# A change to a kernel

A Trainium2 kernel in raw Bass. Each change is traced through the code before it is run; then its result is given, and at the end why.

## The inputs

From the reference program:

~~~python
kernel_name = 'mk_adaln_ffn_d2_seqx_r8_3db213'
~~~

The reference program's inputs, by name, type and shape:

~~~text
x: float32 [128, 32, 256]
itok_B_0_7: int32 [128]
fside_8xS_0: float32 [8, 32]
itok_B_0_6: int32 [128]
L0_cond_weights: float32 [8, 32, 32]
L0_ffn_gate_w: float32 [8, 256]
L0_ffn_w1: float32 [8, 176, 256]
L0_ffn_w2: float32 [8, 256, 176]
L0_ffn_w3: float32 [8, 176, 256]
L0_ffn_sw1: float32 [352, 256]
L0_ffn_sw2: float32 [256, 352]
L0_ffn_sw3: float32 [352, 256]
L1_cond_W: float32 [256, 256]
L1_cond_A: float32 [8, 16, 256]
L1_cond_Bm: float32 [8, 256, 16]
L1_cond_scalings: float32 [8]
L1_ffn_w_gating: float32 [2, 256, 1024]
L1_ffn_w_linear: float32 [1024, 256]
~~~

## The kernel

This version passes the check below. Parts that the changes do not touch are left out, as marked.

~~~python
from contextlib import ExitStack
import numpy as np
import concourse.bass as bass
from concourse import mybir
F32 = mybir.dt.float32
F32R = mybir.dt.float32r
BF16 = mybir.dt.bfloat16
F16 = mybir.dt.float16
F8 = mybir.dt.float8e4
I32 = mybir.dt.int32
ALU = mybir.AluOpType
ACT = mybir.ActivationFunctionType
AX = mybir.AxisListType
P = 128
BATCH, CH, D = 128, 32, 256
TOK = BATCH * CH
TILES = TOK // P
GT = 4
GTOK = GT * P
GROUPS = TILES // GT
BPT = P // CH
E, INNER = 8, 176
SHARED = 2 * INNER
# ... lines 24 to 26 left out
SCH = [(0, SC), (SC, SC), (2 * SC, SHARED - 2 * SC)]
KC = D // P
HID = 1024
HC = HID // P
# ... lines 31 to 45 stand in the diff
C_PACK = C_J + P
C_TOKEN = C_PACK + SLOT_TILES
C_COLS = C_TOKEN + TILES
# ... lines 49 to 51 left out
def adaln_ffn(nc, subjects, adapters, consts, table, rows, x, gate, sw13, sw2, rw13, rw2, l1w, scal, wgate, wlin, out, kept, slots_out):
# ... lines 53 to 57 left out
    with ctx:
        base = [(nc.sbuf_base + 63) // 64 * 64]
        def at(name, shape, dt, place=None):
            place = base if place is None else place
            size = int(np.prod(shape[1:])) * mybir.dt.size(dt)
            t = nc.alloc_sbuf_tensor_at(name, shape, dt, offset=place[0])
            place[0] += (size + 63) // 64 * 64
            return t
# ... lines 66 to 69 left out
        cst = at("cst", [P, C_COLS], F32)
        xres = at("xres", [P, TILES, D], F32)
        prob = at("prob", [P, 2, TILES], F32)
# ... lines 73 to 75 left out
        tword = at("tword", [1, WORDS], I32)
        early = [base[0]]
        tabr = at("tabr", [P, TROW, E], F32, early)
        hot = at("hot", [P, TILES, E], F32, early)
# ... lines 80 to 97 left out
        w13raw = at("w13raw", [P, E, KC * SHARED], F32, [after_routed - 8 * 2 * D * E - 4 * KC * SHARED * E])
        w2raw = at("w2raw", [P, E, 2 * D], F32, [after_routed - 4 * 2 * D * E])
        xt_at = base[0]
# ... lines 101 to 108 stand in the diff
        top = [top_at]
        sw13h = at("sw13h", [P, KC, 2 * SHARED], F32R, top)
        sw13l = at("sw13l", [P, KC, 2 * SHARED], F32R, top)
        sw2h = at("sw2h", [SC, 3, D], F32R, top)
        sw2l = at("sw2l", [SC, 3, D], F32R, top)
        pr = [xt_at]
# ... lines 115 to 125 left out
        assert pr[0] <= rings_at + 40 * GTOK, (pr[0], rings_at)
        pr = [rings_at + 40 * GTOK]
        yr = at("yr", [P, 2, 2 * D], F32, pr)
        after_rings = pr[0]
        pc = [after_rings]
        l1h = at("l1h", [P, 4, D], F32R, pc)
        l1l = at("l1l", [P, 4, D], F32R, pc)
# ... lines 133 to 141 stand in the diff
        def xtr_of(g):
# ... lines 143 to 148 stand in the diff
        ps_ = [hidden_at]
        hidden_s = hidden("", ps_)
        assert ps_[0] <= routing_at, (ps_[0], routing_at)
        pl = [rings_at]
# ... lines 153 to 159 stand in the diff
        r3 = at("r3", [P, TILES, E], F32, pq)
        oh1 = at("oh1", [P, TILES, E], F32, pq)
        oh2 = at("oh2", [P, TILES, E], F32, pq)
        upto = at("upto", [P, E, TILES], BF16, pq)
        s1 = at("s1", [P, TILES], F32, pq)
        s2 = at("s2", [P, TILES], F32, pq)
        s3 = at("s3", [P, 2, TILES], F32, pq)
        segm = at("segm", [P, E, TILES], BF16, [pq[0]])
        n1 = at("n1", [P, E], I32, pq)
        n2 = at("n2", [P, E], I32, pq)
        nt = at("nt", [P, E], F32, pq)
        nn = at("nn", [P, E, E], F32, pq)
        start = at("start", [P, E], F32, pq)
        end = at("end", [P, E], F32, pq)
        lowb = at("lowb", [P, P], BF16, pq)
        onesb = at("onesb", [P, P], BF16, pq)
# ... lines 176 to 195 stand in the diff
        xm = at("xm", [P, 2, GT, D], F32, q)
        xmh = at("xmh", [P, KC, GTOK], F32R, q)
        xml = at("xml", [P, KC, GTOK], F32R, q)
        xaf = at("xaf", [P, GTOK], F32, q)
        xah = at("xah", [P, GTOK], F32R, q)
        xal = at("xal", [P, GTOK], F32R, q)
        h8 = at("h8", [P, 2, KC, GTOK], F8, q)
# ... lines 203 to 210 left out
        S = {}
        def s(name):
            if name not in S:
                S[name] = sem(name)
            return S[name]
# ... lines 216 to 222 stand in the diff
                     "comb_a comb_done xm_T xm_hi xm_split xa_done xa_m xa_hi xa_split H_done h8_ready "
                     "gate_done up2_done gel_ready ff1_ready act_ready act8_ready down_done ob_ready fin_ready last0 last1").split():
            s(name)
        x_first = [sem(f"x_first{h}") for h in range(2)]
        x_in = [sem(f"x_in{g}") for g in range(GROUPS)]
        w_in = [sem(f"w_in{g}") for g in range(GROUPS)]
        rw_in = [sem(f"rw_in{k}") for k in range(2)]
        kept_early = sem("kept_early")
        kept_late = sem("kept_late")
# ... lines 232 to 244 left out
        def _(sp):
            sp.dma_start(subj[:, :], subjects).then_inc(s("subj_in"), 16)
            sp.dma_start(tabr[:, :, :].rearrange("p j e -> p (j e)"), table).then_inc(s("table_in"), 16)
            for h in range(2):
                sp.dma_start(xres[:, 2 * h:2 * h + 2, :], x_t[0][:, 2 * h:2 * h + 2, :]).then_inc(x_first[h], 16)
            for g in range(1, GROUPS):
                sp.dma_start(xres[:, g * GT:(g + 1) * GT, :], x_t[g]).then_inc(x_in[g], 16)
            sp.dma_start(swst[:, :], sw13).then_inc(s("sw_in"), 16)
            sp.dma_start(sw2st[:, :], sw2).then_inc(s("sw_in"), 16)
            sp.wait_ge(s("sw_in"), 32)
            for e in (0, E // 2):
                for raw, src in ((w13raw, rw13), (w2raw, rw2)):
                    sp.dma_start(raw[:, e:e + E // 2, :].rearrange("p a f -> p (a f)"),
                                 src[:, e:e + E // 2, :].rearrange("p a f -> p (a f)")).then_inc(rw_in[e // (E // 2)], 16)
            for g in range(GROUPS):
# ... lines 260 to 265 stand in the diff
                if p >= 2:
                    sp.wait_ge(s("w_cast"), p - 1)
                for st, src, cols in ((wgst, wgate, WG_COLS), (wlst, wlin, WL_COLS)):
                    sp.dma_start(st[:, p * cols:(p + 1) * cols], src[:, p * cols:(p + 1) * cols]).then_inc(st_in[p % 2], 16)
            for i in range(PAIRS):
                if i % 2 == 0 and i // 2 < W_STEPS:
                    load_step(i // 2)
                sp.wait_ge(s("y_kept"), i + 1)
                sp.dma_start(slots_out_t[i], yr[:, i % 2].rearrange("p (j f) -> p j f", j=2)).then_inc(y_out[i % 2], 16)
            for k in range(2):
                sp.wait_ge(y_out[k], 16 * PAIRS // 2)
            sp.sem_inc(s("y_stored"), 1)
            for g in range(GROUPS - 1):
                sp.wait_ge(s("fin_ready"), g * 2 + 2)
                sp.dma_start(out_t[g], fin[:, g % 2]).then_inc(o_out[g % 2], 16)
            for h, ready in ((0, "last0"), (1, "last1")):
                sp.wait_ge(s(ready), 1)
                sp.dma_start(out_t[GROUPS - 1][:, 2 * h:2 * h + 2, :], fin[:, 1, 2 * h:2 * h + 2, :]).then_inc(o_out[1], 16)
            sp.wait_ge(o_out[0], 16 * GROUPS // 2)
            sp.wait_ge(o_out[1], 16 * GROUPS // 2 + 16)
        @block.gpsimd
        def _(pool):
# ... lines 288 to 292 left out
            for t in range(PICKED * GT, TILES):
                pool.indirect_dma_start(out=wrow[:, t, :], out_offset=None, in_=rows,
                                        in_offset=bass.IndirectOffsetOnAxis(rowi[:, t:t + 1], 0)).then_inc(w_in[t // GT], 16)
            for e in range(POOL_WEIGHTS):
                pool.wait_ge(s("rw_hi"), e + 1)
                for raw, hi, lo in ((w13raw, w13h, w13l), (w2raw, w2h, w2l)):
# ... lines 299 to 307 stand in the diff
            pool.wait_ge(kept_early, 16 * (GROUPS - 2))
            pool.wait_ge(kept_late, 16 * 2)
            for i in range(PAIRS):
# ... lines 311 to 342 left out
        def _(act):
            act.dma_start(cst[:, C_BLK:C_PACK], consts[:, C_BLK:C_PACK]).then_inc(s("const_in"), 16)
            act.dma_start(cst[:, 0:C_BLK], consts[:, 0:C_BLK]).then_inc(s("shapes_in"), 16)
            act.dma_start(gatew[:, :, :], gate).then_inc(s("gate_in"), 16)
            act.dma_start(cst[:, C_PACK:C_COLS], consts[:, C_PACK:C_COLS]).then_inc(s("shapes_in"), 16)
            act.dma_start(scl[:, :], scal).then_inc(s("gate_in"), 16)
            act.dma_start(idi[:, :], adapters.partition_broadcast(P)).then_inc(s("ids_in"), 16)
            def conditioned(i):
                for j in range(GT):
# ... lines 352 to 362 stand in the diff
            act.wait_ge(s("sw_in"), 32)
            for k in range(KC):
                act.activation(sw13h[:, k, :], swst[:, k * 2 * SHARED:(k + 1) * 2 * SHARED], ACT.Copy).then_inc(s("sw_hi"), 1)
# ... lines 366 to 374 stand in the diff
                    act.wait_ge(s("g_done"), i * 3 + c + 1)
                    if c >= 2:
                        act.wait_ge(s("h_ready"), i * 3 + c - 1)
                    act.activation(sil[0:rows, b, :], bank[b][0:rows, :], ACT.Silu).then_inc(s("sil_ready"), 1)
                    act.wait_ge(s("h_ready"), i * 3 + c + 1)
                    if c == 0 and not first:
                        act.wait_ge(s("z_done"), i * 2)
                    act.activation(hsh[0:rows, c, :], hsf[0:rows, b, :], ACT.Copy).then_inc(s("hh_ready"), 1)
            def routed_weight_hi(i):
                act.activation(w13h[:, i, :], w13raw[:, i, :], ACT.Copy)
                act.activation(w2h[:, i, :], w2raw[:, i, :], ACT.Copy).then_inc(s("rw_hi"), 1)
            act.wait_ge(rw_in[0], 32)
            act.wait_ge(s("sw_split"), KC + 1)
            act.wait_ge(s("xt_ready"), TILES)
            routed_weight_hi(0)
            routed_weight_hi(1)
            act.wait_ge(s("m_sub"), 1)
# ... lines 392 to 408 stand in the diff
            def routed_silu(i):
                for j in range(2):
                    act.wait_ge(s("up_done"), 2 * i + j + 1)
                    act.activation(silr[:, j, :], bank[j][:, 0:INNER], ACT.Silu).then_inc(s("silr_ready"), 1)
            def routed_h_hi(i):
                act.wait_ge(s("hr_T"), i + 1)
                act.activation(hrh[:, :, :, :].rearrange("p a b c -> p (a b c)"), bank[4][:, :], ACT.Copy).then_inc(s("hr_hi"), 1)
            def routed_y(i, k, first=False):
# ... lines 417 to 419 left out
                act.activation(yr[:, k, :], bank[5 + k][:, :], ACT.Copy).then_inc(s("y_kept"), 1)
# ... lines 421 to 428 left out
            def second_hi(q):
                act.wait_ge(s("l1_in"), 16)
                act.activation(l1h[:, q, :], l1st[:, q, :], ACT.Copy).then_inc(s("l1_hi"), 1)
# ... lines 432 to 443 left out
            def x_hi(g, first=False):
# ... lines 445 to 447 left out
                for c in range(KC):
                    act.activation(xmh[:, c, :], bank[4 + c][:, :], ACT.Copy).then_inc(s("xm_hi"), 1)
            def xa_hi(g):
                act.wait_ge(s("xa_m"), g + 1)
                act.activation(xah[:, :], xaf[:, :], ACT.Copy).then_inc(s("xa_hi"), 1)
            def gelu(g, c, first=False):
# ... lines 454 to 459 left out
                act.activation(ff1[:, b, :], bank[2 + b][:, :], ACT.Copy).then_inc(s("ff1_ready"), 1)
            def down_out(g, h, first=False):
# ... lines 462 to 464 left out
                act.activation(ob[:, 2 * h:2 * h + 2, :].rearrange("p a b -> p (a b)"), bank[6 + h][:, :],
                               ACT.Copy).then_inc(s("ob_ready"), 1)
# ... lines 467 to 482 left out
        def _(dve):
            links = [0]
            def link(ins):
                links[0] += 1
                ins.then_inc(s("c_link"), 1)
                dve.wait_ge(s("c_link"), links[0])
# ... lines 489 to 503 left out
            def block_diagonal(t0, t1):
# ... lines 505 to 509 left out
                dve.tensor_tensor(
                    bd[:, i % 2, t0 % GT:t0 % GT + n], wrow[:, t0:t1, 0:CH].unsqueeze(2).broadcast_to([P, n, BPT, CH]),
                    cst[:, C_BLK:C_BLK + BPT].unsqueeze(1).unsqueeze(3).broadcast_to([P, n, BPT, CH]), ALU.mult
                    ).then_inc(s("bd_ready"), 1)
            def keep_xT(i):
                for h in range(2):
                    dve.wait_ge(s("T_done"), i * 2 + h + 1)
                    dve.tensor_copy(xT_of(i)[:, :, 2 * h * P:(2 * h + 2) * P].rearrange("p c (j q) -> p j c q", j=2),
# ... lines 518 to 525 stand in the diff
                select_rows(2 * h, 2 * h + 2)
                block_diagonal(2 * h, 2 * h + 2)
            select_rows(GT, 2 * GT)
# ... lines 529 to 532 left out
            def shared_weight_lo(k):
                dve.wait_ge(s("sw_hi"), k + 1)
                if k < KC:
                    dve.tensor_tensor(sw13l[:, k, :], swst[:, k * 2 * SHARED:(k + 1) * 2 * SHARED],
                                      sw13h[:, k, :].bitcast(F32), ALU.subtract).then_inc(s("sw_split"), 1)
# ... lines 538 to 541 left out
            for i in range(1, GROUPS - 2):
# ... lines 543 to 547 left out
                if i == 3:
                    dve.wait_ge(s("gate_in"), 32)
                    dve.wait_ge(s("ids_in"), 16)
                    dve.tensor_scalar(amask[:, :], idi[:, :], cst[:, C_ADAPTER:C_ADAPTER + 1], scl[:, 0:1],
                                      ALU.is_equal, ALU.mult)
                block_diagonal((i + 2) * GT, (i + 3) * GT)
                if i >= 4:
                    shared_weight_lo(i - 4)
            keep_xT(GROUPS - 2)
# ... lines 557 to 562 stand in the diff
                    hidden_lo(i, c, buffers)
            def hidden_mul(i, c, buffers=hidden_s):
                sil, hsf, _, _ = buffers
                rows, b = SCH[c][1], c % 2
                dve.wait_ge(s("sil_ready"), i * 3 + c + 1)
                dve.wait_ge(s("u_done"), i * 3 + c + 1)
                dve.tensor_tensor(hsf[0:rows, b, :], sil[0:rows, b, :], bank[2 + b][0:rows, :],
                                  ALU.mult).then_inc(s("h_ready"), 1)
            def hidden_lo(i, c, buffers=hidden_s):
                _, hsf, hsh, hsl = buffers
                rows, b = SCH[c][1], c % 2
                dve.wait_ge(s("hh_ready"), i * 3 + c + 1)
                dve.tensor_tensor(hsl[0:rows, c, :], hsf[0:rows, b, :], hsh[0:rows, c, :].bitcast(F32),
                                  ALU.subtract).then_inc(s("hs_split"), 1)
            def add_shared(i, halves=range(2)):
                for h in halves:
                    dve.wait_ge(s("z_done"), i * 2 + h + 1)
                    rows = xres[:, bass.ds(i * GT + 2 * h, 2), :].rearrange("p a b -> p (a b)")
                    dve.tensor_tensor(rows, rows, bank[6 + h][:, :], ALU.add).then_inc(s("z_added"), 1)
            def routed_weight_lo(i):
                dve.wait_ge(s("rw_hi"), i + 1)
                for raw, hi, lo in ((w13raw, w13h, w13l), (w2raw, w2h, w2l)):
                    ins = dve.tensor_tensor(lo[:, i, :], raw[:, i, :], hi[:, i, :].bitcast(F32), ALU.subtract)
                ins.then_inc(s("rw_split"), 1)
            def over_e(v):
                return v.unsqueeze(2).broadcast_to([P, TILES, E])
            desc = cst[:, C_DESC:C_DESC + E].unsqueeze(1).broadcast_to([P, TILES, E])
            logit = bank[5][:, 0:TILES * E].rearrange("p (t e) -> p t e", t=TILES)
# ... lines 591 to 617 stand in the diff
            link(dve.tensor_copy(nt[:, :], n2[:, :]))
            link(dve.tensor_tensor(nn[:, :, :], nt[:, :].unsqueeze(1).broadcast_to([P, E, E]),
# ... lines 620 to 692 stand in the diff
                                  ALU.subtract).then_inc(s("xr_split"), 1)
            def routed_mul(i):
                for j in range(2):
                    dve.wait_ge(s("silr_ready"), 2 * i + j + 1)
                    dve.tensor_tensor(hr[:, j, 0:P], silr[:, j, 0:P], bank[j][:, INNER:INNER + P], ALU.mult)
                    dve.tensor_tensor(hr[:, j, P:2 * P].rearrange("p (a b) -> p a b", a=2)[:, :, 0:REST],
                                      silr[:, j, P:INNER].unsqueeze(1).broadcast_to([P, 2, REST]),
                                      bank[j][:, INNER + P:2 * INNER].unsqueeze(1).broadcast_to([P, 2, REST]),
                                      ALU.mult).then_inc(s("hr_ready"), 1)
            def routed_h_lo(i):
# ... lines 703 to 706 left out
                dve.tensor_tensor(hrh[low, :, 1, :], of_tile[low, :, 1, :], hrh[low, :, 1, :].bitcast(F32),
                                  ALU.subtract).then_inc(s("hr_split"), 1)
            dve.wait_ge(s("hs_split"), EARLY * 3)
# ... lines 710 to 742 left out
            def combine_a(g, k, j):
                dve.scalar_tensor_tensor(ga[:, k, j, :], ga[:, k, j, :], prob[:, 0, bass.ds(g * GT + j, 1)],
                                         xres[:, bass.ds(g * GT + j, 1), :].rearrange("p a b -> p (a b)"),
                                         ALU.mult, ALU.add).then_inc(s("comb_a"), 1)
            def combine_b(g, k, j):
                dve.wait_ge(s("comb_a"), g * GT + j + 1)
                dve.scalar_tensor_tensor(xm[:, k, j, :], gb[:, k, j, :], prob[:, 1, bass.ds(g * GT + j, 1)],
                                         ga[:, k, j, :], ALU.mult, ALU.add).then_inc(s("comb_done"), 1)
            def gathered(g, k):
                dve.wait_ge(yg_in[k], g * 64 + 64 * k)
            def x_lo(g):
                for c in range(KC):
                    dve.wait_ge(s("xm_hi"), g * KC + c + 1)
                    dve.tensor_tensor(xml[:, c, :], bank[4 + c][:, :], xmh[:, c, :].bitcast(F32),
                                      ALU.subtract).then_inc(s("xm_split"), 1)
            def xa_mask(g):
                nb = GT * BPT
                dve.wait_ge(s("xa_done"), g + 1)
                dve.tensor_tensor(xaf[:, :].rearrange("p (b c) -> p b c", b=nb), bank[4][:, :].rearrange("p (b c) -> p b c", b=nb),
                                  amask[:, bass.ds(g * nb, nb)].unsqueeze(2).broadcast_to([P, nb, CH]),
                                  ALU.mult).then_inc(s("xa_m"), 1)
            def xa_lo(g):
                dve.wait_ge(s("xa_hi"), g + 1)
                dve.tensor_tensor(xal[:, :], xaf[:, :], xah[:, :].bitcast(F32), ALU.subtract).then_inc(s("xa_split"), 1)
# ... lines 767 to 771 left out
            def gated(g, c, first):
# ... lines 773 to 780 left out
                dve.tensor_tensor(actb[:, c % 4, :], gel[:, b, :], ff1[:, b, :], ALU.mult).then_inc(s("act_ready"), 1)
# ... lines 782 to 835 left out
            for h in range(2):
                dve.wait_ge(s("ob_ready"), 2 * GROUPS - 1 + h)
                if h == 0:
                    dve.wait_ge(o_out[1], 16 * (GROUPS // 2 - 1))
# ... lines 840 to 844 left out
        def _(pe):
# ... lines 846 to 862 left out
            def transpose_xt(i, first=False):
                for h in range(2):
# ... lines 865 to 867 left out
                    for j in range(2 * h, 2 * h + 2):
                        for c in range(KC):
                            col = ((j - 2 * h) * KC + c) * P
                            ins = pe.transpose(bank[6 + h][:, col:col + P], xtr_of(i)[:, j, c * P:(c + 1) * P], ident)
                    ins.then_inc(s("T_done"), 1)
            def router(i):
                pe.wait_ge(s("xtT_ready"), i * 2 + 2)
                for j in range(GT):
                    col = (i * GT + j) * E
# ... lines 877 to 879 left out
                ins.then_inc(s("logit_psum"), 1)
# ... lines 881 to 894 left out
            def ranks():
                pe.wait_ge(s("r_ob"), 1)
                pe.matmul(bank[4][:, 0:TILES * E], lowb[:, :], ohb[:, :, :].rearrange("p e t -> p (e t)"),
                          start=True, stop=False, skip_group_check=True)
                pe.wait_ge(s("c_prep"), 3)
                pe.matmul(bank[4][:, 0:TILES * E], onesb[:, :], upto[:, :, :].rearrange("p e t -> p (e t)"),
                          start=False, stop=False, skip_group_check=True)
                pe.matmul(bank[4][:, TILES * E:TILES * E + E], onesb[:, :], upto[:, :, TILES - 1:TILES].rearrange("p e t -> p (e t)"),
                          start=False, stop=True, skip_group_check=True).then_inc(s("r_rank"), 1)
# ... lines 904 to 910 stand in the diff
                if c1 == ENTRIES:
                    ins.then_inc(s("r_listed"), 1)
            def shared_up(i, first=False, parts=range(6)):
                if parts[0] == 0:
                    pe.wait_ge(s("xs_split"), i + 1)
                for part in parts:
                    c, factor = part // 2, part % 2
                    r0, rows = SCH[c]
                    if c >= 2 or not first:
                        pe.wait_ge(s("h_ready" if factor else "sil_ready"), i * 3 + (c - 1 if c >= 2 else 0))
# ... lines 921 to 927 stand in the diff
                if not first and chunks[0] == 0:
                    pe.wait_ge(s("z_added"), i * 2)
                for c in chunks:
                    rows = SCH[c][1]
                    pe.wait_ge(s("hs_split"), i * 3 + c + 1)
                    for j in range(GT):
                        ins = three(bank[6 + j // 2][:, (j % 2) * D:(j % 2 + 1) * D],
                                    hsh[0:rows, c, j * P:(j + 1) * P], hsl[0:rows, c, j * P:(j + 1) * P],
                                    sw2h[0:rows, c, :], sw2l[0:rows, c, :], c == 0 and j % 2 == 0, c == 2)
                        if c == 2 and j % 2 == 1:
                            ins.then_inc(s("z_done"), 1)
            pe.wait_ge(s("sw_split"), KC + 1)
            shared_up(0, True, parts=[0])
            router(GROUPS - 2)
            shared_up(0, True, parts=[1])
# ... lines 943 to 954 stand in the diff
            listed(ENTRIES // 2, ENTRIES)
            shared_up(EARLY - 1, parts=range(4, 6))
            shared_down(EARLY - 1, chunks=range(2))
            def routed_T(i, k, first=False):
# ... lines 959 to 961 left out
                for j in range(2):
                    for c in range(KC):
                        col = (j * KC + c) * P
# ... lines 965 to 977 left out
            def routed_hT(i, first=False):
# ... lines 979 to 981 left out
                for j in range(2):
                    for c in range(2):
                        col = (j * 2 + c) * P
                        ins = pe.transpose(bank[4][:, col:col + P], hr[:, j, c * P:(c + 1) * P], ident)
                ins.then_inc(s("hr_T"), 1)
            def routed_down(i, k, experts, first=False):
# ... lines 988 to 990 left out
                elif i == 1:
                    pe.wait_ge(s("z_added"), 2 * EARLY)
                for j in range(2):
# ... lines 994 to 996 left out
                    both = w2h[0:LO_AT + REST, bass.ds(experts[j], 1), D:2 * D].rearrange("p a f -> p (a f)")
                    rest = w2l[0:LO_AT + REST, bass.ds(experts[j], 1), D:2 * D].rearrange("p a f -> p (a f)")
                    pe.matmul(dst, hrh[0:LO_AT + REST, j, 1, :], rest, start=False, stop=False, skip_group_check=True)
# ... lines 1000 to 1006 stand in the diff
            experts = experts_of(0)
            pe.wait_ge(s("h_ready"), EARLY * 3)
            routed_T(0, 0, True)
            shared_down(EARLY - 1, chunks=[2])
            routed_T(1, 1, True)
            pe.wait_ge(s("rw_split"), E - POOL_WEIGHTS)
            pe.wait_ge(s("rw_split_pool"), POOL_WEIGHTS)
# ... lines 1014 to 1065 left out
            def ffn_down(g, half, first, chunks=range(HC)):
                if chunks[0] == 0:
                    if not first:
                        pe.wait_ge(s("ob_ready"), g * 2)
                    elif half == 0:
                        pe.wait_ge(s("z_added"), 2 * GROUPS)
                last = g == GROUPS - 1
                if not last:
                    pe.wait_ge(s("act8_ready"), g * HC + (chunks[-1] + 1 if half == 0 else HC))
# ... lines 1075 to 1116 left out
def _constants():
    c = np.zeros((P, C_COLS), np.float32)
    p = np.arange(P)
    c[:, C_ID:C_ID + P] = np.eye(P)
    c[:, C_LOW:C_LOW + P] = p[:, None] < p[None, :]
    c[:, C_BLK:C_BLK + BPT] = (p // CH)[:, None] == np.arange(BPT)[None]
    c[:, C_CHAN] = p % CH
    c[:, C_ADAPTER] = p // 16
    c[:, C_DESC:C_DESC + E] = E - np.arange(E)
# ... lines 1126 to 1132 stand in the diff
    a = a.reshape(*a.shape[:-2], k, parts, a.shape[-1])
    return np.moveaxis(a, -2, 0)
def kernel(x, itok_B_0_7, fside_8xS_0, itok_B_0_6, L0_cond_weights, L0_ffn_gate_w, L0_ffn_w1, L0_ffn_w2, L0_ffn_w3,
# ... lines 1136 to 1141 left out
    for c, (r0, rows) in enumerate(SCH):
# ... lines 1143 to 1146 left out
    for at in (0, LO_AT):
# ... lines 1148 to 1151 left out
    ins = {
# ... lines 1153 to 1155 left out
        "table": np.tile(table.transpose(1, 2, 0).reshape(CH, TROW * E), (BPT, 1)),
# ... lines 1157 to 1180 left out
~~~

## The check

Each version is built for the chip and then run in the instruction-level simulator with its race detector on. The run must end, and the outputs must be finite and agree with the reference within bounds. A version can fail by a data race, a semaphore race, a deadlock, NaN or inf, wrong values, a read of memory that it has not written, or a refusal by the build. The simulator fills memory that was never written with NaN and refuses most reads of bytes that still belong to an earlier tile.

## Change 1, to the kernel above

~~~diff
--- before.py
+++ after.py
@@ -31,15 +31,15 @@
 SLOT_TILES = 2 * TILES + E
 PAIRS = SLOT_TILES // 2
 WORDS = SLOT_TILES // 8
-SHIFT = 15
 W_STEPS = PAIRS // 2 - 2
 WG_COLS = KC * 2 * HID // W_STEPS
 WL_COLS = HC * D // W_STEPS
 L1_PARTS = 4
 EARLY = GROUPS - 2
 ENTRIES = 2 * TILES
-FIRST_LANES = 28
-POOL_WEIGHTS = 4
+FIRST_LANES = 36
+POOL_WEIGHTS = 3
+POOL_PLACES = 40
 PICKED = 3
 TROW = CH + 1
 C_ID, C_LOW, C_BLK, C_CHAN, C_ADAPTER, _, C_DESC, C_EXCL, C_J = 0, 128, 256, 260, 261, 262, 264, 272, 336
@@ -101,8 +101,9 @@
         xtT = at("xtT", [P, GROUPS - 1, KC, GTOK], F32)
         pf = [xt_at]
         places = at("places", [P, ENTRIES, SLOT_TILES], F16, pf)
-        lanes_first = at("lanes_first", [P, FIRST_LANES, P], F16, pf)
+        lanes_rest = at("lanes_rest", [P, ENTRIES - FIRST_LANES, P], F16, pf)
         assert pf[0] <= xt_at + 16 * KC * GTOK, pf
+        xtL = at("xtL", [P, GROUPS - 2, KC, GTOK], F32R, [xt_at])
         rings_at = base[0]
         hidden_at = rings_at + 4 * GT * D
         top_at = (nc.sbuf_usable_end - 8 * (KC * 2 * SHARED + 3 * D)) // 64 * 64
@@ -133,9 +134,9 @@
         wg8 = at("wg8", [P, KC, 2, HID], F8, pc)
         wl8 = at("wl8", [P, HC, D], F8, pc)
         px = [pc[0]]
+        xtL_last = at("xtL_last", [P, KC, GTOK], F32R, [px[0]])
         xtT_last = at("xtT_last", [P, KC, GTOK], F32, px)
-        xsh = at("xsh", [P, KC, GTOK], F32R, px)
-        xsl = at("xsl", [P, KC, GTOK], F32R, px)
+        xsh = at("xsh", [P, 2, KC, GTOK], F32R, px)
         assert px[0] <= top_at, (px[0], top_at)
         xtr = at("xtr", [P, GROUPS - 1, GT, D], F32, [rings_at])
         routing_at = rings_at + 4 * (GROUPS - 1) * GT * D
@@ -143,6 +144,10 @@
             return xtr[:, g] if g < GROUPS - 1 else xtr_last[:, :, :]
         def xT_of(g):
             return xtT[:, g] if g < GROUPS - 1 else xtT_last[:, :, :]
+        def x_hi_of(i):
+            return xsh[:, i % 2 if i <= EARLY else 0]
+        def x_lo_of(i):
+            return xtL[:, i] if i < EARLY else xsh[:, 1] if i == EARLY else xtL_last[:, :, :]
         def hidden(name, place):
             return (at("sil" + name, [SC, 2, GTOK], F32, place), at("hsf" + name, [SC, 2, GTOK], F32, place),
                     at("hsh" + name, [SC, 3, GTOK], F32R, place), at("hsl" + name, [SC, 3, GTOK], F32R, place))
@@ -153,7 +158,7 @@
         hidden_late = hidden("_late", pl)
         assert pl[0] <= rings_at + 40 * GTOK, (pl[0], rings_at)
         pq = [routing_at]
-        lanes_rest = at("lanes_rest", [P, ENTRIES - FIRST_LANES, P], F16, [routing_at])
+        lanes_first = at("lanes_first", [P, FIRST_LANES, P], F16, [routing_at])
         te_at = [pq[0]]
         r1 = at("r1", [P, TILES, E], F32, pq)
         r2 = at("r2", [P, TILES, E], F32, pq)
@@ -176,20 +181,16 @@
         ohb = at("ohb", [P, E, TILES], BF16, pq)
         lanei = at("lanei", [P, ENTRIES], I32, pq)
         placei = at("placei", [P, ENTRIES], I32, pq)
-        pq = [max(pq[0], routing_at + 2 * P * (ENTRIES - FIRST_LANES))]
+        pq = [max(pq[0], routing_at + 2 * P * FIRST_LANES)]
         seq = at("seq", [P, P], F16, pq)
         lanef = at("lanef", [P, ENTRIES], F16, pq)
         placef = at("placef", [P, ENTRIES], F32, pq)
+        placeh = at("placeh", [P, ENTRIES], F16, pq)
         assert pq[0] <= pc[0], (pq[0], pc[0])
         te1 = at("te1", [1, SLOT_TILES, E], F32, te_at)
         te2 = at("te2", [1, SLOT_TILES], F32, te_at)
         te3 = at("te3", [1, SLOT_TILES], F32, te_at)
-        low5 = at("low5", [1, WORDS], F32, te_at)
-        high3 = at("high3", [1, WORDS], F32, te_at)
-        next2 = at("next2", [1, WORDS], F32, te_at)
-        lowi = at("lowi", [1, WORDS], I32, te_at)
-        highi = at("highi", [1, WORDS], I32, te_at)
-        highs = at("highs", [1, WORDS], I32, te_at)
+        words = at("words", [1, WORDS], F32, te_at)
         q = [after_routed - 8 * (KC * SHARED * E + 2 * D * E)]
         ga = at("ga", [P, 2, GT, D], F32, q)
         gb = at("gb", [P, 2, GT, D], F32, q)
@@ -216,7 +217,7 @@
         for name in ("ids_in subj_in table_in const_in shapes_in gate_in sw_in hot_ready rowi_ready rows_ready c_link c_prep bd_ready "
                      "cond_done xt_ready T_done xtT_ready logit_psum "
                      "m_sub m_exp r_ob r_rank r_digits r_lanes r_places r_listed r_perm r_expert sw_hi sw_split "
-                     "xs_hi xs_split g_done u_done sil_ready h_ready hh_ready hs_split z_done z_added "
+                     "r_equal r_scaled xs_hi xs_split g_done u_done sil_ready h_ready hh_ready hs_split z_done z_added "
                      "rw_hi rw_split rw_split_pool "
                      "xr_T xr_hi xr_split up_done silr_ready hr_ready hr_T hr_hi hr_split y_done y_kept "
                      "l1_in l1_hi w_cast l1_ready y_stored "
@@ -260,6 +261,7 @@
                 sp.wait_ge(s("xt_ready"), g * GT + GT)
                 sp.dma_start(kept_t[g], xtr_of(g)).then_inc(kept_early if g < GROUPS - 2 else kept_late, 16)
             sp.wait_ge(s("r_perm"), 1)
+            sp.wait_ge(s("u_done"), EARLY * 3)
             sp.wait_ge(s("xs_split"), EARLY + 1)
             sp.dma_start(l1st[:, :, :], l1w).then_inc(s("l1_in"), 16)
             def load_step(p):
@@ -299,9 +301,10 @@
                     ins = pool.tensor_tensor(lo[:, e, :], raw[:, e, :], hi[:, e, :].bitcast(F32), ALU.subtract)
                 ins.then_inc(s("rw_split_pool"), 1)
             pool.wait_ge(s("r_digits"), 1)
-            pool.wait_ge(s("xs_split"), 3)
-            for c in range(ENTRIES):
+            for c in range(POOL_PLACES):
                 t = c % TILES
+                if c % 28 == 0:
+                    pool.wait_ge(s("u_done"), (c // 28 + 1) * 3)
                 pool.tensor_scalar(places[:, c, :], cst[:, C_J:C_J + SLOT_TILES], placef[:, c:c + 1],
                                    cst[:, C_TOKEN + t:C_TOKEN + t + 1], ALU.is_equal, ALU.mult).then_inc(s("r_places"), 1)
             pool.wait_ge(s("r_perm"), 1)
@@ -352,11 +355,11 @@
                     act.wait_ge(s("cond_done"), i * GT + j // 2 * 2 + 2)
                     act.activation(xtr_of(i)[:, j, :], bank[COND[i % 2][j // 2]][:, (j % 2) * D:(j % 2 + 1) * D], ACT.Identity,
                                    bias=wrow[:, i * GT + j, CH:CH + 1]).then_inc(s("xt_ready"), 1)
-            def shared_x_hi(i, first=False):
+            def shared_x_hi(i):
                 act.wait_ge(s("xtT_ready"), i * 2 + 2)
-                if not first:
-                    act.wait_ge(s("u_done"), i * 3)
-                act.activation(xsh[:, :, :].rearrange("p a b -> p (a b)"), xT_of(i)[:, :, :].rearrange("p a b -> p (a b)"),
+                if i >= 2:
+                    act.wait_ge(s("u_done"), (i - 1 if i <= EARLY else i) * 3)
+                act.activation(x_hi_of(i).rearrange("p a b -> p (a b)"), xT_of(i)[:, :, :].rearrange("p a b -> p (a b)"),
                                ACT.Copy).then_inc(s("xs_hi"), 1)
             for g in range(4):
                 conditioned(g)
@@ -366,9 +369,10 @@
                 conditioned(4 + k)
             act.activation(sw2h[:, :, :].rearrange("p a b -> p (a b)"), sw2st[:, :], ACT.Copy).then_inc(s("sw_hi"), 1)
             conditioned(6)
-            shared_x_hi(0, True)
+            shared_x_hi(0)
             conditioned(7)
-            def shared_act(i, buffers=hidden_s, first=False):
+            shared_x_hi(1)
+            def shared_act(i, buffers=hidden_s, first=False, between=()):
                 sil, hsf, hsh, _ = buffers
                 for c, (_, rows) in enumerate(SCH):
                     b = c % 2
@@ -392,17 +396,31 @@
             act.activation(r2[:, :, :], r1[:, :, :], ACT.Exp).then_inc(s("m_exp"), 1)
             act.wait_ge(kept_early, 16 * (GROUPS - 2))
             shared_act(0, first=True)
-            shared_x_hi(1)
+            shared_x_hi(2)
             routed_weight_hi(2)
+            act.wait_ge(kept_late, 16 * 2)
+            act.wait_ge(rw_in[1], 32)
+            shared_act(1)
+            shared_x_hi(3)
             routed_weight_hi(3)
-            for i in range(1, EARLY):
-                shared_act(i)
-                shared_x_hi(i + 1)
-                if i == 1:
-                    act.wait_ge(kept_late, 16 * 2)
-                    act.wait_ge(rw_in[1], 32)
-                if i + 3 < E:
-                    routed_weight_hi(i + 3)
+            routed_weight_hi(4)
+            shared_act(2)
+            shared_x_hi(4)
+            routed_weight_hi(5)
+            routed_weight_hi(6)
+            shared_act(3)
+            shared_x_hi(5)
+            routed_weight_hi(7)
+            def token_places(c0, c1):
+                for c in range(c0, c1):
+                    t = c % TILES
+                    act.wait_ge(s("r_equal"), c - POOL_PLACES + 1)
+                    act.activation(places[:, c, :], places[:, c, :], ACT.Copy, scale=cst[:, C_TOKEN + t:C_TOKEN + t + 1]
+                                   ).then_inc(s("r_scaled"), 1)
+            token_places(POOL_PLACES, ENTRIES)
+            shared_act(4)
+            shared_x_hi(6)
+            shared_act(5)
             def routed_x_hi(i, k):
                 act.wait_ge(s("xr_T"), i + 1)
                 act.activation(xgh[:, k, :], bank[2 + k][:, :], ACT.Copy).then_inc(s("xr_hi"), 1)
@@ -518,8 +536,12 @@
                                     bank[6 + h][:, :].rearrange("p (j c q) -> p j c q", j=2, c=KC)).then_inc(s("xtT_ready"), 1)
             def shared_x_lo(i):
                 dve.wait_ge(s("xs_hi"), i + 1)
-                dve.tensor_tensor(xsl[:, :, :].rearrange("p a b -> p (a b)"), xT_of(i)[:, :, :].rearrange("p a b -> p (a b)"),
-                                  xsh[:, :, :].bitcast(F32).rearrange("p a b -> p (a b)"), ALU.subtract).then_inc(s("xs_split"), 1)
+                if i == EARLY:
+                    dve.wait_ge(s("u_done"), EARLY * 3)
+                elif i <= 1:
+                    dve.wait_ge(s("logit_psum"), i + 1)
+                dve.tensor_tensor(x_lo_of(i).rearrange("p a b -> p (a b)"), xT_of(i)[:, :, :].rearrange("p a b -> p (a b)"),
+                                  x_hi_of(i).bitcast(F32).rearrange("p a b -> p (a b)"), ALU.subtract).then_inc(s("xs_split"), 1)
             dve.wait_ge(s("table_in"), 16)
             dve.wait_ge(s("hot_ready"), 1)
             for h in range(2):
@@ -557,6 +579,7 @@
             shared_weight_lo(2)
             shared_x_lo(0)
             keep_xT(GROUPS - 1)
+            shared_x_lo(1)
             def shared_mul(i, chunks=range(3), buffers=hidden_s):
                 for c in chunks:
                     hidden_mul(i, c, buffers)
@@ -591,27 +614,34 @@
             dve.wait_ge(s("logit_psum"), GROUPS)
             link(dve.tensor_reduce(s1[:, :], logit, AX.X, ALU.max))
             dve.tensor_tensor(r1[:, :, :], logit, over_e(s1[:, :]), ALU.subtract).then_inc(s("m_sub"), 1)
+            hidden_mul(0, 0)
             dve.wait_ge(s("m_exp"), 1)
             link(dve.tensor_reduce(s2[:, :], r2[:, :, :], AX.X, ALU.add))
             link(dve.reciprocal(s1[:, :], s2[:, :]))
             link(dve.tensor_tensor(r3[:, :, :], r2[:, :, :], over_e(s1[:, :]), ALU.mult))
-            def pick(scores, hot, top, tmp, near):
+            hidden_lo(0, 0)
+            def pick_top(scores, top, tmp):
                 link(dve.tensor_reduce(top, scores, AX.X, ALU.max))
                 link(dve.tensor_tensor(tmp, scores, over_e(top), ALU.is_equal))
+            def pick_first(hot, tmp, near):
                 link(dve.tensor_tensor(tmp, tmp, desc, ALU.mult))
                 link(dve.tensor_reduce(near, tmp, AX.X, ALU.max))
                 link(dve.tensor_tensor(hot, tmp, over_e(near), ALU.is_equal))
-            pick(r3[:, :, :], oh1[:, :, :], prob[:, 0, :], r1[:, :, :], s1[:, :])
-            shared_mul(0, [0])
+            pick_top(r3[:, :, :], prob[:, 0, :], r1[:, :, :])
+            pick_first(oh1[:, :, :], r1[:, :, :], s1[:, :])
+            hidden_mul(0, 1)
             link(dve.scalar_tensor_tensor(r2[:, :, :], oh1[:, :, :], -2.0, r3[:, :, :], ALU.mult, ALU.add))
-            pick(r2[:, :, :], oh2[:, :, :], prob[:, 1, :], r1[:, :, :], s1[:, :])
-            shared_mul(0, [1])
+            pick_top(r2[:, :, :], prob[:, 1, :], r1[:, :, :])
+            hidden_lo(0, 1)
+            pick_first(oh2[:, :, :], r1[:, :, :], s1[:, :])
+            hidden_mul(0, 2)
             link(dve.tensor_tensor(ohb[:, :, :].rearrange("p e t -> p t e"), oh1[:, :, :], oh2[:, :, :], ALU.add))
             dve.wait_ge(s("c_prep"), 3)
             dve.tensor_tensor_scan(upto[:, :, :].rearrange("p e t -> p (e t)"), segm[:, :, :].rearrange("p e t -> p (e t)"),
                                    ohb[:, :, :].rearrange("p e t -> p (e t)"), 0.0, ALU.mult, ALU.add).then_inc(s("r_ob"), 1)
-            shared_mul(0, [2])
-            shared_x_lo(1)
+            hidden_lo(0, 2)
+            shared_x_lo(2)
+            hidden_mul(1, 0)
             dve.wait_ge(s("r_rank"), 1)
             link(dve.tensor_scalar(n1[:, :], bank[4][:, TILES * E:TILES * E + E], float(P - 1), None, ALU.add))
             link(dve.tensor_scalar(n2[:, :], n1[:, :], 7, None, ALU.arith_shift_right))
@@ -620,73 +650,92 @@
                                    cst[:, C_EXCL:C_EXCL + E * E].rearrange("p (a b) -> p a b", a=E), ALU.mult))
             link(dve.tensor_reduce(start[:, :], nn[:, :, :], AX.X, ALU.add))
             dve.tensor_tensor(end[:, :], start[:, :], nt[:, :], ALU.add)
+            hidden_lo(1, 0)
+            add_shared(0)
             link(dve.scalar_tensor_tensor(r3[:, :, :], start[:, :].unsqueeze(1).broadcast_to([P, TILES, E]), float(P),
                                           bank[4][:, 0:TILES * E].rearrange("p (e t) -> p t e", t=TILES), ALU.mult, ALU.add))
             dve.tensor_tensor(r1[:, :, :], r3[:, :, :], oh1[:, :, :], ALU.mult)
+            hidden_mul(1, 1)
             link(dve.tensor_tensor(r2[:, :, :], r3[:, :, :], oh2[:, :, :], ALU.mult))
             dve.tensor_reduce(s3[:, 0, :], r1[:, :, :], AX.X, ALU.add)
+            hidden_lo(1, 1)
             link(dve.tensor_reduce(s3[:, 1, :], r2[:, :, :], AX.X, ALU.add))
             link(dve.tensor_copy(slot[:, :, :], s3[:, :, :]))
             flat = slot[:, :, :].rearrange("p k t -> p (k t)")
-            dve.tensor_scalar(lanei[:, :], flat, P - 1, None, ALU.bitwise_and)
             link(dve.tensor_scalar(placei[:, :], flat, 7, None, ALU.arith_shift_right))
             dve.tensor_copy(placef[:, :], placei[:, :]).then_inc(s("r_digits"), 1)
+            hidden_mul(1, 2)
+            link(dve.tensor_scalar(lanei[:, :], flat, P - 1, None, ALU.bitwise_and))
             dve.tensor_copy(lanef[:, :], lanei[:, :])
-            add_shared(0)
-            shared_mul(1, [0, 1])
-            link(dve.tensor_tensor(te1[:, :, :], cst[0:1, C_J:C_J + SLOT_TILES].unsqueeze(2).broadcast_to([1, SLOT_TILES, E]),
-                                   end[0:1, :].unsqueeze(1).broadcast_to([1, SLOT_TILES, E]), ALU.is_ge))
-            link(dve.tensor_reduce(te2[:, :], te1[:, :, :], AX.X, ALU.add))
-            link(dve.tensor_scalar(te3[:, :], te2[:, :], float(E - 1), None, ALU.min))
-            link(dve.tensor_tensor(te2[:, :], te3[:, :], cst[0:1, C_PACK:C_PACK + SLOT_TILES], ALU.mult))
-            by_word = te2[:, :].rearrange("p (q m) -> p q m", m=8)
-            dve.tensor_reduce(low5[:, :], by_word[:, :, 0:5], AX.X, ALU.add)
-            dve.tensor_reduce(high3[:, :], by_word[:, :, 5:8], AX.X, ALU.add)
-            link(dve.tensor_reduce(next2[:, :], by_word[:, :, 0:2], AX.X, ALU.add))
-            dve.tensor_copy(lowi[:, :], low5[:, :])
-            dve.tensor_copy(highi[:, WORDS - 1:WORDS], high3[:, WORDS - 1:WORDS])
-            link(dve.scalar_tensor_tensor(highi[:, 0:WORDS - 1], next2[:, 1:WORDS], float(E ** 3), high3[:, 0:WORDS - 1],
-                                          ALU.mult, ALU.add))
-            link(dve.tensor_scalar(highs[:, :], highi[:, :], SHIFT, None, ALU.logical_shift_left))
-            link(dve.tensor_tensor(tword[:, :], highs[:, :], lowi[:, :], ALU.bitwise_or))
-            dve.sem_inc(s("r_expert"), 1)
-            shared_mul(1, [2])
-            shared_x_lo(2)
-            add_shared(1)
+            hidden_lo(1, 2)
+            shared_x_lo(3)
             def one_hot_lanes(c0, c1):
                 dst = lanes_first[:, c0:c1, :] if c1 <= FIRST_LANES else lanes_rest[:, c0 - FIRST_LANES:c1 - FIRST_LANES, :]
                 dve.tensor_tensor(dst, seq[:, :].unsqueeze(1).broadcast_to([P, c1 - c0, P]),
                                   lanef[:, c0:c1].unsqueeze(2).broadcast_to([P, c1 - c0, P]), ALU.is_equal
                                   ).then_inc(s("r_lanes"), c1 - c0)
-            shared_mul(2)
-            shared_x_lo(3)
-            add_shared(2)
-            dve.wait_ge(s("xs_split"), 4)
-            one_hot_lanes(0, 14)
-            shared_mul(3, [0])
-            one_hot_lanes(14, 28)
-            shared_mul(3, [1])
-            one_hot_lanes(28, 40)
-            shared_mul(3, [2])
+            def one_hot_places(c0, c1):
+                dve.tensor_tensor(places[:, c0:c1, :], seq[:, 0:SLOT_TILES].unsqueeze(1).broadcast_to([P, c1 - c0, SLOT_TILES]),
+                                  placeh[:, c0:c1].unsqueeze(2).broadcast_to([P, c1 - c0, SLOT_TILES]), ALU.is_equal
+                                  ).then_inc(s("r_equal"), c1 - c0)
+            hidden_mul(2, 0)
+            add_shared(1)
+            hidden_lo(2, 0)
+            link(dve.tensor_tensor(te1[:, :, :], cst[0:1, C_J:C_J + SLOT_TILES].unsqueeze(2).broadcast_to([1, SLOT_TILES, E]),
+                                   end[0:1, :].unsqueeze(1).broadcast_to([1, SLOT_TILES, E]), ALU.is_ge))
+            link(dve.tensor_reduce(te2[:, :], te1[:, :, :], AX.X, ALU.add))
+            hidden_mul(2, 1)
+            link(dve.tensor_scalar(te3[:, :], te2[:, :], float(E - 1), None, ALU.min))
+            link(dve.tensor_tensor(te2[:, :], te3[:, :], cst[0:1, C_PACK:C_PACK + SLOT_TILES], ALU.mult))
+            link(dve.tensor_reduce(words[:, :], te2[:, :].rearrange("p (q m) -> p q m", m=8), AX.X, ALU.add))
+            dve.tensor_copy(tword[:, :], words[:, :]).then_inc(s("r_expert"), 1)
+            hidden_lo(2, 1)
             shared_x_lo(4)
-            add_shared(3)
-            one_hot_lanes(40, 52)
-            shared_mul(4, [0])
-            one_hot_lanes(52, 64)
-            shared_mul(4, [1])
+            dve.tensor_copy(placeh[:, :], placei[:, :])
+            hidden_mul(2, 2)
+            one_hot_lanes(0, 12)
+            hidden_lo(2, 2)
+            one_hot_lanes(12, 24)
+            one_hot_lanes(24, FIRST_LANES)
+            hidden_mul(3, 0)
+            add_shared(2, [0])
+            hidden_lo(3, 0)
+            add_shared(2, [1])
+            dve.wait_ge(s("u_done"), 9)
+            one_hot_places(POOL_PLACES, POOL_PLACES + 12)
+            hidden_mul(3, 1)
+            one_hot_places(POOL_PLACES + 12, ENTRIES)
+            hidden_lo(3, 1)
+            shared_x_lo(5)
+            hidden_mul(3, 2)
+            routed_weight_lo(3)
+            hidden_lo(3, 2)
+            one_hot_lanes(FIRST_LANES, FIRST_LANES + 12)
+            hidden_mul(4, 0)
+            add_shared(3, [0])
+            hidden_lo(4, 0)
+            add_shared(3, [1])
+            dve.wait_ge(s("u_done"), 12)
+            hidden_mul(4, 1)
+            one_hot_lanes(FIRST_LANES + 12, ENTRIES)
+            hidden_lo(4, 1)
+            hidden_mul(4, 2)
             routed_weight_lo(4)
-            shared_mul(4, [2])
-            shared_x_lo(5)
-            add_shared(4)
+            hidden_lo(4, 2)
             routed_weight_lo(5)
-            shared_mul(5, [0])
+            hidden_mul(5, 0)
+            add_shared(4, [0])
+            hidden_lo(5, 0)
+            add_shared(4, [1])
             routed_weight_lo(6)
-            shared_mul(5, [1])
+            hidden_mul(5, 1)
+            routed_weight_lo(7)
+            hidden_lo(5, 1)
             dve.wait_ge(s("r_listed"), 1)
             dve.tensor_scalar(perm[:, :], bank[5][:, 0:SLOT_TILES], float(MIDDLE), None, ALU.add).then_inc(s("r_perm"), 1)
-            shared_mul(5, [2])
-            routed_weight_lo(7)
-            shared_x_lo(6)
+            hidden_mul(5, 2)
+            shared_x_lo(EARLY)
+            hidden_lo(5, 2)
             def routed_x_lo(i, k):
                 dve.wait_ge(s("xr_hi"), i + 1)
                 dve.tensor_tensor(xgl[:, k, :], bank[2 + k][:, :], xgh[:, k, :].bitcast(F32),
@@ -904,7 +953,10 @@
             def listed(c0, c1):
                 for c in range(c0, c1):
                     pe.wait_ge(s("r_lanes"), c + 1)
-                    pe.wait_ge(s("r_places"), c + 1)
+                    if c < POOL_PLACES:
+                        pe.wait_ge(s("r_places"), c + 1)
+                    else:
+                        pe.wait_ge(s("r_scaled"), c - POOL_PLACES + 1)
                     lane = lanes_first[:, c, :] if c < FIRST_LANES else lanes_rest[:, c - FIRST_LANES, :]
                     ins = pe.matmul(bank[5][:, 0:SLOT_TILES], lane, places[:, c, :],
                                     start=(c == 0), stop=(c == ENTRIES - 1), skip_group_check=True)
@@ -921,7 +973,7 @@
                     col = factor * SHARED + r0
                     for k in range(KC):
                         ins = three(bank[2 * factor + c % 2][0:rows, :], sw13h[:, k, col:col + rows],
-                                    sw13l[:, k, col:col + rows], xsh[:, k, :], xsl[:, k, :], k == 0, k == KC - 1)
+                                    sw13l[:, k, col:col + rows], x_hi_of(i)[:, k, :], x_lo_of(i)[:, k, :], k == 0, k == KC - 1)
                     ins.then_inc(s("u_done" if factor else "g_done"), 1)
             def shared_down(i, buffers=hidden_s, first=False, chunks=range(3)):
                 _, _, hsh, hsl = buffers
@@ -943,12 +995,14 @@
             router(GROUPS - 1)
             shared_up(0, True, parts=range(2, 6))
             shared_down(0, first=True, chunks=range(2))
+            shared_up(1, parts=range(2))
             ranks()
             shared_down(0, first=True, chunks=[2])
             for i in range(1, EARLY - 1):
-                shared_up(i)
-                shared_down(i)
-            shared_up(EARLY - 1, parts=range(2))
+                shared_up(i, parts=range(2, 6))
+                shared_down(i, chunks=range(2))
+                shared_up(i + 1, parts=range(2))
+                shared_down(i, chunks=[2])
             pe.wait_ge(s("m_sub"), 1)
             listed(0, ENTRIES // 2)
             shared_up(EARLY - 1, parts=range(2, 4))
@@ -1000,7 +1054,7 @@
                     ins = pe.matmul(dst, hrh[0:LO_AT + REST, j, 1, :], both, start=False, stop=True, skip_group_check=True)
                 ins.then_inc(s("y_done"), 1)
             def experts_of(q):
-                word = pe.value_load(tword[0:1, q:q + 1], min_val=0, max_val=E ** 10 - 1)
+                word = pe.value_load(tword[0:1, q:q + 1], min_val=0, max_val=E ** 8 - 1)
                 one = [(word // E ** m) % E for m in range(8)]
                 return [one[m:m + 2] for m in range(0, 8, 2)]
             pe.wait_ge(s("r_expert"), 1)
@@ -1126,7 +1180,7 @@
     c[:, C_EXCL:C_EXCL + E * E] = (np.arange(E)[None, :] < np.arange(E)[:, None]).reshape(1, -1)
     c[:, C_J:C_PACK] = np.arange(P)
     c[:, C_TOKEN:] = np.arange(TILES)[None, :] * P + p[:, None] - MIDDLE
-    c[:, C_PACK:C_TOKEN] = E ** (np.arange(SLOT_TILES) % 8 % 5)
+    c[:, C_PACK:C_TOKEN] = E ** (np.arange(SLOT_TILES) % 8)
     return c
 def _by_partition(a, parts=P):
     k = a.shape[-2] // parts
~~~

### Trace

1. Hunks in order.
- Constants: FIRST_LANES 36, POOL_WEIGHTS 3, POOL_PLACES 40, SHIFT gone.
- `lanes_rest` moves behind `places` at `xt_at`. `xtL` aliases `xtT`, and `xtL_last` aliases `xtT_last`. `xsh` gets two slots and `xsl` goes.
- `lanes_first` moves to `routing_at`; `placeh` and `words` are new.
- Semaphores `r_equal` and `r_scaled` are new.
- SP adds a `u_done` wait. Pool writes 40 places behind `u_done`.
- ACT: `shared_x_hi` waits change, its queue is reordered, and `token_places` is new.
- DVE: in-place `shared_x_lo`, and mul/lo steps interleaved with routing.
- PE: `listed` waits, `shared_up`/`shared_down` interleaved, `ranks` later.
- Words are packed base 8, eight digits each.

2. Sizes: TILES 32, GROUPS 8, EARLY 6, SLOT_TILES 72, ENTRIES 64. `places` is 64*144 = 9216 bytes and `lanes_rest` 28*256 = 7168. The sum is 16384, equal to the assert's 16*2*512. Routing: 28672 + 9216 + 256 + 128 + 256 + 128 = 38656 past `rings_at`. `pc` stands at 24576 + 8192 + 6144 = 38912. The assert holds with 256 bytes left.

3. Does anything overwrite `xtL` while PE reads it? Group i occupies bytes 4096i onward. Pool entries 0 to 27 end at 4032 and wait for `u_done` 3. Entries 28 to 39 end at 5760 and wait for 6. DVE entries 40 to 63 end at 9216, behind `u_done` 9. Lanes 36 to 47 reach 12288, also behind 9, and lanes 48 to 63 reach 16384 behind `u_done` 12. Each group's `shared_up` has finished by then.

4. Are the `xsh` slots reused safely? `shared_x_hi(2)` waits for `u_done` 3, (3) for 6, (4) for 9, (5) for 12 and (6) for 15. Slot 0 was last used by group 4 when group 6 takes it. `shared_x_lo(6)` writes slot 1, last used by group 5, behind `dve.wait_ge(s("u_done"), EARLY * 3)`. The counts fit.

5. In-place `shared_x_lo` destroys the router's input. Groups 0 and 1 wait for `logit_psum` i+1; later ones follow `dve.wait_ge(s("logit_psum"), GROUPS)`. The ACT read is covered by `xs_hi`.

6. `placeh` is written before `hidden_mul(2, 2)`. `hidden_lo(2, 2)` waits for ACT's `hh_ready`, which follows that mul's `h_ready`, so the copy has finished before `one_hot_places` reads it. `lanes_first` bytes 0 to 9216 cover r1 through `placei`. PE's reads of `upto`, `ohb`, `lowb` and `onesb` end before `r_rank`, which DVE has already waited for.

7. Do the queues advance? First trip: ACT finishes the Exp and enters `shared_act(0)`. DVE has issued `m_sub` and then `hidden_mul(0, 0)`, so `h_ready` becomes 1. `hidden_lo(0, 0)`, `hidden_mul(0, 1)`, `hidden_lo(0, 1)` and `hidden_mul(0, 2)` follow in order. `h_ready` reaches 3, `shared_act(0)` ends, and `shared_x_hi(2)` raises `xs_hi` to 3 (calls 0 and 1 gave 2). DVE's `shared_x_lo(2)` needs exactly 3.

8. Group 1: PE's `shared_up(1, parts=range(2))` needs `sil_ready` 3, `h_ready` 3 and `xs_split` 2, all available; `ranks()` then needs `r_ob`, which DVE issues after `hidden_mul(0, 2)`. ACT's hsh write waits for `z_done` 2, given by `shared_down` chunk 2 after `hidden_lo(0, 2)`. DVE runs mul(1,0), lo(1,0), `add_shared(0)`, mul(1,1), lo(1,1), mul(1,2), lo(1,2), and only then `shared_x_lo(3)`. `h_ready` is 6, so `shared_act(1)` ends and `shared_x_hi(3)` makes `xs_hi` 4. The wait for 4 is met.

9. Group 2: the DVE order is `hidden_mul(2, 0)`, `add_shared(1)`, `hidden_lo(2, 0)`, the te work, `hidden_mul(2, 1)`, the words, `hidden_lo(2, 1)`, `shared_x_lo(4)`, the `placeh` copy, `hidden_mul(2, 2)`. At `shared_x_lo(4)`, `dve.wait_ge(s("xs_hi"), i + 1)` wants 5, and `h_ready` is 8.

10. Can ACT supply the fifth `xs_hi`? Its order is `shared_x_hi(3)`, `routed_weight_hi(3)`, `routed_weight_hi(4)`, `shared_act(2)`, `shared_x_hi(4)`. Inside `shared_act(2)` at c = 2, `act.wait_ge(s("h_ready"), i * 3 + c + 1)` wants 9. The ninth `h_ready` comes only from `hidden_mul(2, 2)`, which sits behind DVE's blocked wait. `xs_hi` stays at 4.

11. Does the new `between=()` parameter break this cycle? The printed loop body never uses it, and the call is plain `shared_act(2)`. `xs_hi` is incremented only in `shared_x_hi`. ACT cannot pass its wait to run a later call. So DVE waits for ACT and ACT for DVE. PE cannot help, since neither count is PE's.

12. The same shape recurs: `shared_x_lo(5)` precedes `hidden_mul(3, 2)`, while `shared_x_hi(5)` follows `shared_act(3)`. By contrast `shared_x_lo(6)` is sound, because `shared_x_hi(6)` precedes `shared_act(5)`.

13. Remaining places. Each packed word is at most 8^8 - 1 = 16777215, below 2^24, so its fp32 sum is exact. Weight shares are 3 on Pool and DVE calls 3 to 7, five, matching `E - POOL_WEIGHTS`. `r_scaled` reaches 24 and `listed` wants 24 at c = 63. The Pool gather layout after `r_perm` is in left-out lines and is not judged.

14. Ranking: the printed lines show no race before this point. The cycle at `xs_hi` 5 against `h_ready` 9 depends on no timing, and it stops the kernel midway through shared group 2. The forecast is a deadlock.

Verdict before the run: it deadlocks (chance of passing: 3 in 100).

### Result

The version failed with a data race.

~~~text
RaceCondition: Single-core race (core 0)
WRITE(hsf_103) without proper synchronization with prior op READ(hsf_103) which is DVE instruction #67, but this WRITE is only synchronized with DVE instructions through #65.
Prior Instruction I-2180 : DVE TensorTensor wait:S[hh_ready]>=3 out=[dt.float32r@hsl_105_set+1024:[[1536, 116], [1, 512]]] in=[dt.float32@hsf_103_set:[[1024, 116], [1, 512]], dt.float32@hsh_104_set+1024:[[1536, 116], [1, 512]]] op=AluOpType.subtract  update:S[hs_split]++1
Current Instruction I-2185 : DVE TensorTensor wait:S[u_done]>=4 out=[dt.float32@hsf_103_set:[[1024, 118], [1, 512]]] in=[dt.float32@sil_102_set:[[1024, 118], [1, 512]], dt.float32@bank2_set:[[512, 118], [1, 512]]] op=AluOpType.mult  update:S[h_ready]++1
~~~

## Trying a fix

The READ line is `hidden_lo(0, 2)` (`hh_ready` 3, 116 rows, half 0 of `hsf`); the WRITE line is `hidden_mul(1, 0)` (`u_done` 4), ordered only through DVE #65, short of #67. The change moved `shared_up(i + 1, parts=range(2))` before chunk 2 of `shared_down(i)`, the next mul before `add_shared(i)`, and `shared_x_lo(i + 1)` ahead of that subtraction, so no wait covers that subtraction. Groups 1 to 5 share the slip. The repair must order each group's first mul after `hs_split` reaches 3i; `hidden_mul` serves all five. Behind it stands the cycle of steps 9 to 12: `shared_x_lo(4)` and `shared_x_lo(5)` must follow `hidden_mul(2, 2)` and `hidden_mul(3, 2)`. The first move also orders the unlinked read of `words` (bytes 2944 to 2980) before `one_hot_lanes(0, 12)` overwrites it.

~~~diff
--- before.py
+++ after.py
@@ -586,4 +586,6 @@
                     hidden_lo(i, c, buffers)
             def hidden_mul(i, c, buffers=hidden_s):
+                if c == 0 and 0 < i < EARLY:
+                    dve.wait_ge(s("hs_split"), i * 3)
                 sil, hsf, _, _ = buffers
                 rows, b = SCH[c][1], c % 2
@@ -691,7 +693,7 @@
             dve.tensor_copy(tword[:, :], words[:, :]).then_inc(s("r_expert"), 1)
             hidden_lo(2, 1)
-            shared_x_lo(4)
             dve.tensor_copy(placeh[:, :], placei[:, :])
             hidden_mul(2, 2)
+            shared_x_lo(4)
             one_hot_lanes(0, 12)
             hidden_lo(2, 2)
@@ -707,6 +709,6 @@
             one_hot_places(POOL_PLACES + 12, ENTRIES)
             hidden_lo(3, 1)
+            hidden_mul(3, 2)
             shared_x_lo(5)
-            hidden_mul(3, 2)
             routed_weight_lo(3)
             hidden_lo(3, 2)
~~~

Every new `hs_split` wait follows the subtraction that satisfies it in DVE's own order, so it cannot block on later work. With both multiplications issued first, ACT can finish `shared_act(2)` and `shared_act(3)` and raise `xs_hi` to 5 and 6, before PE needs `xs_split` 5 and 6. No space changes. The remaining risk is a further race among the interleaved routing tiles or in left-out placements, such as the routed weights that are now split earlier. Chance of passing: 77 in 100.

The patched version passed the check.

The run confirms that the patched version passes the check; it was not run on a chip. The patch cures the fault for the check. The `hs_split` wait and the two moved calls were tested together, so neither the cycle at `xs_hi` nor the order at `words` is proven by a run. What goes is part of the planned interleaving: both `shared_x_lo` calls start later, and DVE waits for its own subtraction. Groups 6 and 7 keep their old waits.

## Why change 1 failed

The rule comes from the message: a DVE write must be synchronized with the earlier DVE read of the same bytes, and queue order does not count.

Before the change, several chains gave that proof, among them these two. `shared_x_lo(1)` followed `shared_mul(0, [2])`, and PE's `shared_up(1)` waits for `xs_split` 2. `add_shared(0)`, which waits for `z_done` 2 and so for `hs_split` 3, also stood ahead of `shared_mul(1, [0, 1])`.

After it, `xs_split` 2 predates the read, `shared_x_lo(2)` raises a 3 that group 1 does not await, and `sil_ready` 4 implies only `h_ready` 3, from a multiplication issued before the read.

A chip is likely unharmed by this pair: the Trainium skill's TensorE page gives VectorE a strict FIFO queue. Its VectorE page describes a pipeline flush after each op, though an op that is not held can start earlier, and the stale cases measured there are read-after-write, removed by one intervening op. Here `shared_x_lo(2)` intervenes.

On a chip. Only the checker objects to this; by the code and the pages no harm to the result on a chip follows (not run).

The trace in hindsight. Step 8 runs past "mul(1,0)" checking only whether its waits can be met, never whether half 0 of `hsf` is free. No step traced reuse of that buffer, though step 14 claims "the printed lines show no race before this point". `c % 2` gives that half to chunk 2 and to the next group's chunk 0.

The deadlock of steps 9 to 12 recounts correctly: `xs_hi` 5 against `h_ready` 9. It lies behind the race, and no run shows it; the patched version does not have the cycle.

Step 6 asked which tiles `lanes_first` covers but not whether the `tword` copy has finished reading `words`, whose bytes `one_hot_lanes(0, 12)` overwrites with its 3072. Change 1 does not reach that write, because DVE stops at `shared_x_lo(4)` ahead of it; a repair that broke the cycle without ordering the copy would likely expose a second race, which no run shows. In the patched version `shared_x_lo(4)` waits for `xs_hi` 5, which follows `h_ready` 9 and so that copy.

To carry over. When a split producer is moved earlier in a DVE queue, recheck each rotating buffer: name the semaphore by which the next write proves the last read complete, since a wait on the moved producer may have been that proof.
